# A change to a kernel

A Trainium2 kernel in raw Bass. Each change is traced through the code before it is run; then its result is given, and at the end why.

## The inputs

From the reference program:

~~~python
kernel_name = 'mk_perceiver_d1_seqx_r4_c825d0'
~~~

The reference program's inputs, by name, type and shape:

~~~text
x: float32 [32, 32, 1024]
ctx_4096: float32 [32, 257, 1024]
L0_xattn_Wq: float32 [1024, 1024]
L0_xattn_Wk: float32 [1024, 256]
L0_xattn_Wv: float32 [1024, 256]
L0_xattn_Wo: float32 [1024, 1024]
L0_attn_eta: float32 [1]
L0_ffn_gate_w: float32 [1024, 8]
L0_ffn_expert_w: float32 [8, 1024, 1024]
~~~

## The kernel

This version passes the check below. Parts that the changes do not touch are left out, as marked.

~~~python
from contextlib import ExitStack
import concourse.bass as bass
from concourse import mybir
ALU = mybir.AluOpType
ACT = mybir.ActivationFunctionType
AXX = mybir.AxisListType.X
F32 = mybir.dt.float32
F32R = mybir.dt.float32r
U32 = mybir.dt.uint32
I32 = mybir.dt.int32
P = 128
B = 32
SQ = 32
SK = 257
D = 1024
KC = D // P
NH, NG, DH = 32, 8, 32
REP = NH // NG
KV = NG * DH
NT = B * SQ // P
BT = P // SQ
SCALE = DH ** -0.5
EPS = 1e-5
E = 8
SKP = SK + 1
PASSES = ((0, 0), (0, 1), (1, 0))
SLOT = KC * D
SLOT_BYTES = 4 * SLOT
HIGH0, HIGH1, LOW0, LOW1, STAGE = (i * SLOT_BYTES for i in range(5))
EARLY_WO = 3
ROWS_AT = 2 * (2 * NG // 2 * 4 * SKP) + 4 * NG * 2 * P
class Shared:
    def __init__(self, nc, ctx):
        sb = lambda *a: ctx.enter_context(nc.sbuf_tensor(*a))
        self.sem = sem = lambda n: ctx.enter_context(nc.semaphore(n))
        self.ident = sb("ident", [P, P], F32)
        self.base = base = nc.sbuf_base
        sb("shared_map", [P, 4 * SLOT + 4 * D], F32)
        self.at = lambda name, offset, shape, dtype=F32: nc.alloc_sbuf_tensor_at(name, shape, dtype, offset=base + offset)
        self.wkv = [self.at("wkv_" + part, HIGH1 + i * SLOT_BYTES // 2, [P, KC, 2 * KV], F32R) for i, part in enumerate("hl")]
        self.cx = self.at("cx", STAGE, [P, 2, 2, D])
        self.oT = self.at("oT", HIGH0, [P, NT, KC, P])
        place = lambda c: LOW1 + 8 * D * (c + 1) if c < EARLY_WO else LOW1 if c == KC - 1 else HIGH1 + 8 * D * (c - EARLY_WO)
# ... lines 44 to 49 stand in the diff
        self.w = [self.at("w_h", HIGH0, [P, 2 * SLOT], F32R), self.at("w_l", LOW0, [P, 2 * SLOT], F32R)]
        self.banks = [ctx.enter_context(nc.psum_tensor(f"bank{i}", [P, 512], F32)) for i in range(8)]
        self.chunk_loaded = [sem(f"chunk_loaded{c}") for c in range(KC)]
        self.s_done, self.pv_done = sem("s_done"), sem("pv_done")
        self.block = ctx.enter_context(nc.Block(no_gpsimd_drain=True))
        self.cx_loaded = [sem("cx_loaded0"), sem("cx_loaded1")]
def wait_apart(eng, sem, value, passed):
    eng.wait_ge(sem, value)
    if not known(value):
        eng.sem_inc(passed, 1)
def known(t):
    return isinstance(t, int)
class LayerNorm:
    def __init__(self, nc, ctx, sem, name):
        self.stats = ctx.enter_context(nc.sbuf_tensor(name + "_stats", [P, 2, 2, 6], F32))
        self.mean_var = ctx.enter_context(nc.sbuf_tensor(name + "_mean_var", [P, 2, 2], F32))
        self.rstd = ctx.enter_context(nc.sbuf_tensor(name + "_rstd", [P, 2], F32))
        self.var_eps = ctx.enter_context(nc.sbuf_tensor(name + "_var_eps", [P, 2], F32))
        self.minus_half = ctx.enter_context(nc.sbuf_tensor(name + "_minus_half", [P, 1], F32))
        self.eps_added = sem(name + "_eps_added")
        self.stats_ready = sem(name + "_stats_ready")
        self.var_ready = sem(name + "_var_ready")
        self.rstd_ready = sem(name + "_rstd_ready")
    def statistics(self, dve, t, src):
        par = t % 2
        for h in range(2):
            dve.bn_stats(self.stats[:, par, h, :], src[:, h * 512:(h + 1) * 512]).then_inc(self.stats_ready, 1)
        dve.wait_ge(self.stats_ready, 2 * t + 2)
        if t >= 2:
            dve.wait_ge(self.eps_added, t)
        dve.bn_aggr(self.mean_var[:, par, :], self.stats[:, par, :, :].rearrange("p a b -> p (a b)")).then_inc(self.var_ready, 1)
    def normalize(self, dve, t, out, src):
        par = t % 2
        dve.wait_ge(self.rstd_ready, t + 1)
        return dve.tensor_scalar(out, src, self.mean_var[:, par, 0:1], self.rstd[:, par:par + 1], ALU.subtract, ALU.mult)
    def start_gpsimd(self, pool):
        pool.memset(self.minus_half[:, :], -0.5).then_inc(self.eps_added, 1)
        pool.wait_ge(self.eps_added, 1)
    def on_gpsimd(self, pool, t):
        par = t % 2
        pool.wait_ge(self.var_ready, t + 1)
        pool.tensor_scalar(self.var_eps[:, par:par + 1], self.mean_var[:, par, 1:2], EPS, None, ALU.add).then_inc(self.eps_added, 1)
        pool.wait_ge(self.eps_added, t + 2)
        pool.tensor_tensor(self.rstd[:, par:par + 1], self.var_eps[:, par:par + 1], self.minus_half[:, :], ALU.pow).then_inc(self.rstd_ready, 1)
GT = 256
NQ = B * SQ // GT
GB = GT // SQ
UNITS = KC // 2
def context_rows(context, b):
    return context[b:b + 1, 0:2 * P, :].rearrange("o (p a) n -> p (o a n)", a=2)
def cat_index(s):
    j, g = s // 4, s % 4
    return 2 * g + j
def slot_cols(s):
    return slice(s * DH, (s + 1) * DH)
# ... lines 105 to 113 stand in the diff
        sem, block = sh.sem, sh.block
        ident, banks, wkv, cx, oT, wo_s, chunk_loaded, cx_loaded = (
            sh.ident, sh.banks, sh.wkv, sh.cx, sh.oT, sh.wo, sh.chunk_loaded, sh.cx_loaded)
        half = SLOT_BYTES // 2
        KB = 1024
        wq_raw = sh.at("wq_raw", HIGH0, [P, KC, D])
        wq_s = [sh.at("wq_h", LOW0, [P, KC, D], F32R), sh.at("wq_l", LOW1, [P, KC, D], F32R)]
        wkv_raw = sh.at("wkv_raw", STAGE, [P, KC, 2 * KV])
        qs = [[sh.at(f"q{g}_{part}", HIGH0 + (2 * g + i) * half // 2, [P, GB, KC, SQ], F32R) for i, part in enumerate("hl")] for g in range(2)]
        extra = (nc.sbuf_base + 31) // 32 * 32 - sh.base
        sb("attend_map", [P, 53 * KB // 4], F32)
        xT = [[sh.at(f"xT{g}_{part}", extra + (2 * g + i) * 8 * KB, [P, KC, GT], F32R) for i, part in enumerate("hl")] for g in range(2)]
        x_in = sh.at("x_in", extra + 32 * KB, [P, 2, D])
        xn = sh.at("xn", extra + 40 * KB, [P, 2, D])
        clT = [sh.at("clT_" + part, extra + i * 4 * KB, [P, KC, P], F32R) for i, part in enumerate("hl")]
        heads_bytes = 4 * NG * SKP
        last_at, other_at = extra, extra + ROWS_AT
        kcat = [sh.at(f"kcat{i}", at, [P, 4 * 2, SKP], F32R) for i, at in enumerate((other_at, last_at))]
        prob = [sh.at(f"prob{i}", at + heads_bytes, [P, NG, SKP]) for i, at in enumerate((other_at, last_at))]
        pT = sh.at("pT", extra + 2 * heads_bytes, [P, NG, 2 * P])
        qcat = sh.at("qcat", extra + ROWS_AT + 2 * heads_bytes, [P, 2, NG, REP * SQ], F32R)
        assert extra == STAGE + 16 * D and ROWS_AT == 2 * heads_bytes + 8 * KB
        v_sb = sh.at("v_sb", extra + 16 * 8 * SKP + 16 * KB, [P, 2, 2, KV])
        cl = sh.at("cl", extra + 48 * KB, [B, D])
        cT = [sh.at("cT_" + part, LOW0 + i * half, [P, 2, KC, 2 * P], F32R) for i, part in enumerate("hl")]
        late = (nc.sbuf_base + 31) // 32 * 32 - sh.base
        sb("late_map", [P, 4 * SKP + 8], F32)
        zeros = sh.at("zeros", late, [P, 512])
        kT = [sh.at("kT_" + part, at, [P, 2, 2, SKP], F32R) for at, part in zip((LOW1, late), "hl")]
        wo_from = [LOW1 + 8 * D * (c + 1) + 4 * D for c in range(EARLY_WO)] + [LOW0, LOW0 + 4 * D, LOW0 + half, LOW0 + half + 4 * D, LOW1 + 4 * D]
        wo_raw = [sh.at(f"wo_raw{c}", at, [P, D]) for c, at in enumerate(wo_from)]
        kvl = sb("kvl", [B, 2 * KV], F32)
        kl = [sb("kl_" + part, [P, 2, B], F32R) for part in "hl"]
        vl = sb("vl", [P, 2, KV], F32)
        plT = sb("plT", [P, P], F32)
# ... lines 149 to 152 left out
        xT_ps = lambda t: banks[6:8] if t == 1 else banks[0:2]
        warm_ps = banks[5]
        q_ps = lambda n: banks[2 + n % 6]
        kvl_ps, klT_ps = banks[7], banks[6]
        cT_ps, k_ps, v_ps, s_ps = banks[0:2], banks[2], banks[3], banks[4:6]
        turn_ps, last_ps = banks[6][:, 0:2 * P], banks[6][0:NG, 2 * P:3 * P]
        o_ps = banks[7]
# ... lines 160 to 176 left out
        cT_done, cT_h_ready, cT_l_ready = sem("cT_done"), sem("cT_h_ready"), sem("cT_l_ready")
        k_done, kT_h_ready, kT_l_ready, klast_ready = sem("k_done"), sem("kT_h_ready"), sem("kT_l_ready"), sem("klast_ready")
        v_done, v_copied = sem("v_done"), sem("v_copied")
# ... lines 180 to 194 left out
        def _(sp):
# ... lines 196 to 199 left out
            def store_q(g):
                sp.wait_ge(q_l_ready, 2 * UNITS * (g + 1))
                for part in range(2):
                    sp.dma_start(q_dram[part, g * GB:(g + 1) * GB].rearrange("b p n -> p b n"),
                                 qs[g % 2][part][:, :, :, :].rearrange("p b m q -> p b (m q)").bitcast(F32)).then_inc(q_stored[g % 2], 16)
            load_x(0)
            load_x(1)
            for c in range(KC):
                sp.dma_start(wq_raw[:, c, :], wq[c * P:(c + 1) * P, :]).then_inc(chunk_loaded[c], 16)
            load_x(2)
            load_x(3)
            sp.dma_start(cl[:, :], context[:, 2 * P, :]).then_inc(cl_loaded, 16)
            for n, w in enumerate((wk, wv)):
                sp.dma_start(wkv_raw[:, :, n * KV:(n + 1) * KV], w.rearrange("(c p) n -> p c n", p=P)).then_inc(wkv_loaded[n], 16)
            sp.wait_ge(zeros_ready, 1)
            sp.dma_start(vlast_dram.rearrange("b s n -> (b s n)").rearrange("(p n) -> p n", p=P), zeros[:, :]).then_inc(vl_zeroed, 16)
            load_x(4)
            load_x(5)
            store_q(0)
            load_x(6)
            load_x(7)
            store_q(1)
            sp.wait_ge(wkv_l_ready, KC)
            for b in range(2):
                sp.dma_start(cx[:, b, :, :].rearrange("p a n -> p (a n)"), context_rows(context, b)).then_inc(cx_loaded[b], 16)
            store_q(2)
            store_q(3)
            sp.wait_ge(vl_zeroed, 16)
            sp.wait_ge(kvl_copied, 1)
            for s in range(NG):
                sp.dma_start(vlast_dram[:, s, slot_cols(s)], kvl[:, KV + s * DH:KV + (s + 1) * DH]).then_inc(vl_placed, 16)
            def load_wo(c):
                sp.dma_start(wo_raw[c][:, :], wo[c * P:(c + 1) * P, :]).then_inc(chunk_loaded[c], 16)
            for b in range(B):
                par = b % 2
# ... lines 235 to 240 stand in the diff
                sp.wait_ge(klast_ready, 2 * b + 2)
                for part, ready in enumerate((kT_h_ready, kT_l_ready)):
                    sp.wait_ge(ready, b + 1)
                    sp.dma_start(k_dram[part, par], kT[part][:, par, :, :].rearrange("p j n -> p (j n)").bitcast(F32)).then_inc(k_stored[part], 16)
                if b >= 2:
                    sp.wait_ge(s_done, NG * (b - 1))
                for part in range(2):
                    sp.wait_ge(k_stored[part], 16 * b + 16)
# ... lines 249 to 257 stand in the diff
            sp.wait_ge(cT_done, 4 * B)
            for t in range(2):
                sp.dma_start(sh.x_in2[:, t, :], x[t * P:(t + 1) * P, :]).then_inc(sh.x2_loaded[t], 16)
        @block.gpsimd
        def _(pool):
            pool.memset(ident[:, :], 0.0).then_inc(ident_zero, 1)
            pool.wait_ge(ident_zero, 1)
            pool.affine_select(out=ident[:, :], in_=ident[:, :], compare_op=ALU.not_equal, fill=1.0, base=0,
                               pattern=[[-1, P]], channel_multiplier=1).then_inc(ident_ready, 1)
            norm.start_gpsimd(pool)
            for t in range(2):
                norm.on_gpsimd(pool, t)
            pool.wait_ge(xn_ready, 2)
            pool.memset(zeros[:, :], 0.0).then_inc(zeros_ready, 1)
            pool.memset(vl[:, :, :], 0.0).then_inc(pads_ready, 1)
            pool.memset(plT[:, :], 0.0).then_inc(pads_ready, 1)
            for t in range(2, NT):
                norm.on_gpsimd(pool, t)
            pool.wait_ge(q_done, 3 * UNITS)
            for part in range(2):
                pool.memset(clT[part][:, :, :].bitcast(F32), 0.0).then_inc(clT_zeroed, 1)
            pool.wait_ge(q_done, 4 * UNITS)
            pool.wait_ge(vl_zeroed, 16)
            for part in range(2):
                pool.memset(kT[part][:, :, :, SK:SKP].bitcast(F32), 0.0).then_inc(pads_ready, 1)
            pool.wait_ge(xT_done, 2 * NT)
            pool.wait_ge(kl_l_ready, 1)
            def load_qcat(b):
                par, g = b % 2, b // GB
                if b >= 2:
                    pool.wait_ge(s_done, NG * (b - 1))
                pool.wait_ge(q_stored[g % 2], 32 * (g // 2) + 32)
                for c in range(4):
                    pool.dma_start(qcat[c * DH:(c + 1) * DH, par, :, :].rearrange("d (g j) n -> d g (j n)", g=4).bitcast(F32),
                                   q_dram[c // 2, b].rearrange("(g d) n -> d g n", g=4)).then_inc(qcat_loaded[par], 16)
# ... lines 293 to 313 left out
        def _(act):
            def x_high(t):
# ... lines 316 to 318 left out
                for h in range(2):
                    act.wait_ge(xT_done, 2 * t + h + 1)
                    act.activation(xT[g % 2][0][:, 4 * h:4 * h + 4, t % 2 * P:(t % 2 + 1) * P],
                                   xT_ps(t)[h][:, :].rearrange("p (k n) -> p k n", n=P), ACT.Copy).then_inc(xT_h_ready, 1)
            def wq_high(*chunks):
                for c in chunks:
                    act.wait_ge(chunk_loaded[c], 16)
                    act.activation(wq_s[0][:, c, :], wq_raw[:, c, :], ACT.Copy).then_inc(wq_h_ready, 1)
            def wkv_high(*chunks):
                for n in range(2):
                    act.wait_ge(wkv_loaded[n], 16)
                for c in chunks:
                    act.activation(wkv[0][:, c, :], wkv_raw[:, c, :], ACT.Copy).then_inc(wkv_h_ready, 1)
            def q_high(g, *units):
                if g >= 2:
                    act.wait_ge(q_stored[g % 2], 32 * (g // 2))
                for u in units:
                    act.wait_ge(q_done, UNITS * g + u + 1)
                    act.activation(qs[g % 2][0][:, :, 2 * u:2 * u + 2, :].rearrange("p b m q -> p m b q"),
                                   q_ps(UNITS * g + u)[:, :].rearrange("p (m b q) -> p m b q", m=2, q=SQ), ACT.Copy, scale=SCALE).then_inc(q_h_ready, 1)
            def context_high(b, m):
                if b >= 2:
                    act.wait_ge(v_done, b - 1)
                act.wait_ge(cT_done, 4 * b + m + 1)
                act.activation(cT[0][:, b % 2, 2 * m:2 * m + 2, :].rearrange("p a n -> p (a n)"), cT_ps[m % 2][:, :], ACT.Copy).then_inc(cT_h_ready, 1)
# ... lines 344 to 366 left out
            act.activation(clT[0][:, :, 0:B], xT_ps(0)[0][:, 0:KC * B].rearrange("p (k b) -> p k b", b=B), ACT.Copy).then_inc(clT_h_ready, 1)
# ... lines 368 to 371 left out
            act.activation(kvl[:, :], kvl_ps[0:B, :], ACT.Copy).then_inc(kvl_copied, 1)
            act.wait_ge(klT_done, 1)
            act.activation(kl[0][:, :, :].rearrange("p j b -> p (j b)"), klT_ps[:, 0:2 * B], ACT.Copy).then_inc(kl_h_ready, 1)
            context_high(1, 0)
            act.wait_ge(pads_ready, 4)
            for b in range(STEPS):
                project, next_one, heads, rest = stage(b)
                par = b % 2
                for s in range(NG):
                    if next_one and s in (2, 4, 6):
                        context_high(b + 1, s // 2)
                    if s == 0 and 1 <= b and next_one:
                        context_high(b + 1, 0)
                    if heads:
                        act.wait_ge(max_done, NG * (b - 1) + s + 1)
                        act.activation(prob[1 - par][:, s, 0:SK], s_ps[s % 2][:, 0:SK], ACT.Exp, bias=nmax[:, 1 - par, s:s + 1],
                                       accum_out=sums[:, 1 - par, s:s + 1]).then_inc(exp_done, 1)
                    if s == 2 and project:
                        if b >= 2:
                            act.wait_ge(k_stored[0], 16 * b - 16)
                        act.wait_ge(k_done, b + 1)
                        act.activation(kT[0][:, par, :, 0:2 * P], k_ps[:, :].rearrange("p (j n) -> p j n", j=2), ACT.Copy).then_inc(kT_h_ready, 1)
                    i = (s - 2) % NG
                    a = b - 2 if s < 2 else b - 1
                    if i in turned_by_scalar(a) and (rest if s < 2 else heads):
                        copy_turned(act, act.copy, a, i)
                        if i == 7:
                            act.activation(plT[0:NG, :], last_ps, ACT.Copy).then_inc(turn_copied, 1)
                    if s == 3 and rest:
                        act.wait_ge(pv_done, b - 1)
                        act.activation(oT[:, (b - 2) // BT, :, (b - 2) % BT * SQ:((b - 2) % BT + 1) * SQ],
                                       o_ps[:, 0:2 * P].rearrange("p (m q) -> p m q", q=SQ), ACT.Copy).then_inc(o_copied, 1)
                    if s == 6 and project:
                        if b >= 2:
                            act.wait_ge(pv_done, b - 1)
                        act.wait_ge(v_done, b + 1)
                        act.activation(v_sb[:, par, :, :].rearrange("p a n -> p (a n)"), v_ps[:, :], ACT.Copy).then_inc(v_copied, 1)
                    for c in range(KC):
                        if wo_step(c) == (b, s):
                            if c >= EARLY_WO:
                                act.wait_ge(v_done, B)
                            if c == KC - 1:
# ... lines 414 to 423 stand in the diff
                dve.wait_ge(x_loaded[t % 2], t // 2 * 16 + 16)
                norm.statistics(dve, t, x_in[:, t % 2, :])
            def normalized(t):
                if t >= 2:
                    dve.wait_ge(xT_done, 2 * t - 2)
                norm.normalize(dve, t, xn[:, t % 2, :], x_in[:, t % 2, :]).then_inc(xn_ready, 1)
            def x_low(t):
                g = t // 2
                for h in range(2):
                    dve.wait_ge(xT_h_ready, 2 * t + h + 1)
                    rows = (slice(None), slice(4 * h, 4 * h + 4), slice(t % 2 * P, (t % 2 + 1) * P))
                    dve.tensor_tensor(xT[g % 2][1][rows], xT_ps(t)[h][:, :].rearrange("p (k n) -> p k n", n=P),
                                      xT[g % 2][0][rows].bitcast(F32), ALU.subtract).then_inc(xT_l_ready, 1)
            def wq_low(*chunks):
                for c in chunks:
                    dve.wait_ge(wq_h_ready, c + 1)
                    dve.tensor_tensor(wq_s[1][:, c, :], wq_raw[:, c, :], wq_s[0][:, c, :].bitcast(F32), ALU.subtract).then_inc(wq_ready, 1)
            def wkv_low(*chunks):
                for c in chunks:
                    dve.wait_ge(wkv_h_ready, c + 1)
                    dve.tensor_tensor(wkv[1][:, c, :], wkv_raw[:, c, :], wkv[0][:, c, :].bitcast(F32), ALU.subtract).then_inc(wkv_l_ready, 1)
            def q_low(g, *units):
                if g >= 2:
                    dve.wait_ge(q_stored[g % 2], 32 * (g // 2))
                for u in units:
                    dve.wait_ge(q_h_ready, UNITS * g + u + 1)
                    for m in range(2):
                        dve.scalar_tensor_tensor(out=qs[g % 2][1][:, :, 2 * u + m, :],
                                                 in0=q_ps(UNITS * g + u)[:, m * GT:(m + 1) * GT].rearrange("p (b q) -> p b q", q=SQ),
                                                 scalar=SCALE, in1=qs[g % 2][0][:, :, 2 * u + m, :].bitcast(F32),
                                                 op0=ALU.mult, op1=ALU.subtract).then_inc(q_l_ready, 1)
            def context_low(b, m):
                dve.wait_ge(cT_h_ready, 4 * b + m + 1)
                high = cT[0][:, b % 2, 2 * m:2 * m + 2, :].rearrange("p a n -> p (a n)").bitcast(F32)
                dve.tensor_tensor(cT[1][:, b % 2, 2 * m:2 * m + 2, :].rearrange("p a n -> p (a n)"), cT_ps[m % 2][:, :],
                                  high, ALU.subtract).then_inc(cT_l_ready, 1)
# ... lines 460 to 501 left out
            dve.tensor_tensor(clT[1][:, :, 0:B], xT_ps(0)[0][:, 0:KC * B].rearrange("p (k b) -> p k b", b=B),
                              clT[0][:, :, 0:B].bitcast(F32), ALU.subtract).then_inc(clT_l_ready, 1)
# ... lines 504 to 506 left out
            dve.wait_ge(kl_h_ready, 1)
            dve.tensor_tensor(kl[1][:, :, :].rearrange("p j b -> p (j b)"), klT_ps[:, 0:2 * B],
                              kl[0][:, :, :].rearrange("p j b -> p (j b)").bitcast(F32), ALU.subtract).then_inc(kl_l_ready, 1)
            context_low(1, 0)
            def normalize(a, i):
                dve.wait_ge(exp_done, NG * a + i + 1)
                dve.reciprocal(rsums[:, i:i + 1], sums[:, a % 2, i:i + 1]).then_inc(rsum_ready, 1)
                dve.wait_ge(rsum_ready, NG * a + i + 1)
                dve.tensor_scalar(prob[a % 2][:, i, 0:SK], prob[a % 2][:, i, 0:SK], rsums[:, i:i + 1], None, ALU.mult).then_inc(prob_ready, 1)
            for b in range(STEPS):
                project, next_one, heads, rest = stage(b)
                par = b % 2
                for s in range(NG):
                    if heads:
                        dve.wait_ge(s_done, NG * (b - 1) + s + 1)
                        dve.reduce_max(nmax[:, 1 - par, s:s + 1], s_ps[s % 2][:, 0:SK], AXX, negate=True).then_inc(max_done, 1)
                    if next_one and s in (2, 4, 6):
                        context_low(b + 1, s // 2)
                    if s == 0 and 1 <= b and next_one:
                        context_low(b + 1, 0)
                    if s == 0 and rest:
                        normalize(b - 2, NG - 1)
                    if s >= 1 and heads:
                        normalize(b - 1, s - 1)
                    i = (s - 2) % NG
                    a = b - 2 if s < 2 else b - 1
                    if s == 2 and project:
                        if b >= 2:
                            dve.wait_ge(k_stored[1], 16 * b - 16)
                        dve.wait_ge(kT_h_ready, b + 1)
                        dve.tensor_tensor(kT[1][:, par, :, 0:2 * P], k_ps[:, :].rearrange("p (j n) -> p j n", j=2),
                                          kT[0][:, par, :, 0:2 * P].bitcast(F32), ALU.subtract).then_inc(kT_l_ready, 1)
                    if i not in turned_by_scalar(a) and (rest if s < 2 else heads):
                        copy_turned(dve, dve.tensor_copy, a, i)
                    for c in range(KC):
# ... lines 542 to 552 stand in the diff
                pe.wait_ge(xn_ready, t + 1)
                for k in range(KC):
                    if k % 4 == 0 and t >= 2:
                        pe.wait_ge(xT_l_ready, 2 * t - 1 + k // 4)
                    o = pe.transpose(xT_ps(t)[k // 4][:, k % 4 * P:(k % 4 + 1) * P], xn[:, t % 2, k * P:(k + 1) * P], ident[:, :])
                    if k % 4 == 3:
                        o.then_inc(xT_done, 1)
            def q_part(g, m, k):
                u = m // 2
                for n, (w, t) in enumerate(PASSES):
                    o = pe.matmul(q_ps(UNITS * g + u)[:, m % 2 * GT:(m % 2 + 1) * GT], wq_s[w][:, k, m * P:(m + 1) * P], xT[g % 2][t][:, k, :],
                                  start=(m % 2 == 0 and k == 0 and n == 0), stop=(m % 2 == 1 and k == KC - 1 and n == 2), skip_group_check=True)
                if m % 2 == 1 and k == KC - 1:
                    o.then_inc(q_done, 1)
            def first_queries(*chunks):
                for k in chunks:
                    pe.wait_ge(wq_ready, k + 1)
                    if k % 4 == 0:
                        pe.wait_ge(xT_l_ready, 3 + k // 4)
                    for m in range(KC):
                        q_part(0, m, k)
            def queries(g, *units):
                pe.wait_ge(xT_l_ready, 4 * g + 4)
                for u in units:
                    n = UNITS * g + u
                    if n >= 6:
                        pe.wait_ge(q_l_ready, 2 * (n - 5))
                    for m in (2 * u, 2 * u + 1):
                        for k in range(KC):
                            q_part(g, m, k)
            def turn_context(b, m):
                if m == 0:
                    pe.wait_ge(cx_loaded[b % 2], 16 * (b // 2) + 16)
                if 4 * b + m >= 2:
                    pe.wait_ge(cT_l_ready, 4 * b + m - 1)
# ... lines 588 to 590 left out
                        o = pe.transpose(cT_ps[m % 2][:, n * P:(n + 1) * P], cx[:, b % 2, a, k * P:(k + 1) * P], ident[:, :])
                o.then_inc(cT_done, 1)
            def keys(b, quarter, first):
                j = quarter // 2
                for k in range(quarter % 2 * 4 + (0 if first else 2), quarter % 2 * 4 + (2 if first else 4)):
                    for n, (w, t) in enumerate(PASSES):
                        o = pe.matmul(k_ps[:, j * 256:(j + 1) * 256], wkv[w][:, k, j * P:(j + 1) * P], cT[t][:, b % 2, k, :],
                                      start=(j == 0 and k == 0 and n == 0), stop=(j == 1 and k == KC - 1 and n == 2), skip_group_check=True)
                if quarter == 3 and not first:
                    o.then_inc(k_done, 1)
            def values(b, quarter, first):
                a = quarter // 2
                for k in range(quarter % 2 * 4 + (0 if first else 2), quarter % 2 * 4 + (2 if first else 4)):
                    for n, (t, w) in enumerate(PASSES):
                        o = pe.matmul(v_ps[:, a * KV:(a + 1) * KV], cT[t][:, b % 2, k, a * P:(a + 1) * P], wkv[w][:, k, KV:2 * KV],
                                      start=(a == 0 and k == 0 and n == 0), stop=(a == 1 and k == KC - 1 and n == 2), skip_group_check=True)
                if quarter == 3 and not first:
                    o.then_inc(v_done, 1)
            def project(b, s, first):
                if s < 2 and b < B:
                    keys(b, s + 2, first)
                elif 2 <= s < 6 and b < B:
                    if s == 2 and first and b >= 1:
                        pe.wait_ge(v_copied, b)
                    values(b, s - 2, first)
                elif s >= 6 and b + 1 < B:
                    if first:
                        pe.wait_ge(cT_l_ready, 4 * (b + 1) + 2 * (s - 6) + 2)
                        if s == 6 and b >= 0:
                            pe.wait_ge(kT_l_ready, b + 1)
                    keys(b + 1, s - 6, first)
            def first_product(k):
                if k == 0:
                    pe.wait_ge(sh.ot_l_ready, 1)
                    pe.wait_ge(cT_l_ready, 4 * B)
# ... lines 626 to 632 stand in the diff
            def turn_prob(a, i):
                pe.wait_ge(prob_ready, NG * a + i + 1)
                if a > 0 or i > 0:
                    pe.wait_ge(turn_copied, copies_before(a, i))
                for c in range(2):
                    o = pe.transpose(turn_ps[:, c * P:(c + 1) * P], prob[a % 2][:, i, c * P:(c + 1) * P], ident[:, :])
                if i == NG - 1:
                    o = pe.transpose(last_ps, prob[a % 2][:, :, SK - 1], ident[:, :])
                o.then_inc(turned, 1)
            def times_values(a):
                pe.wait_ge(turn_copied, copies_before(a + 1, 0))
                pe.wait_ge(v_copied, a + 1)
                pe.wait_ge(vl_loaded[a % 2], 16 * (a // 2) + 16)
                if a >= 1:
                    pe.wait_ge(o_copied, a)
                for j in range(2):
                    for c in range(3):
                        for g in range(4):
                            i = 4 * j + g
                            values_of = v_sb[:, a % 2, c, slot_cols(i)] if c < 2 else vl[:, a % 2, slot_cols(i)]
                            shares = pT[:, i, c * P:(c + 1) * P] if c < 2 else plT[:, :]
                            o = pe.matmul(o_ps[g * DH:(g + 1) * DH, j * P:(j + 1) * P], values_of, shares,
                                          start=(j == 0 and c == 0), stop=(j == 1 and c == 2), skip_group_check=True)
                o.then_inc(pv_done, 1)
            def keep_busy(turns):
                for _ in range(turns):
                    pe.transpose(warm_ps[:, 0:P], ident[:, :], ident[:, :])
            pe.wait_ge(ident_ready, 1)
            keep_busy(38)
            turn_x(0)
            keep_busy(16)
            turn_x(1)
            keep_busy(8)
            first_queries(0, 1, 2, 3, 4)
            turn_x(2)
# ... lines 668 to 744 left out
def finish(nc, sh, x, eta, gate, expert_w, out, n_dram, slot_dram):
    with ExitStack() as ctx:
        work = nc.sbuf_base - sh.base
        assert work == STAGE + 16 * D
        ctx.enter_context(nc.sbuf_tensor("work", [P, ROWS_AT // 4 + 4 * D], F32))
        sb = lambda *a: ctx.enter_context(nc.sbuf_tensor(*a))
        sem, block = sh.sem, sh.block
        ident, banks, oT, wo_s, w, chunk_loaded = sh.ident, sh.banks, sh.oT, sh.wo, sh.w, sh.chunk_loaded
        x_in, acc = sh.x_in2, sh.at("acc", STAGE, [P, 2, D])
        x2, y, x3, n = (sh.at(name, STAGE + 8 * D * (i + 1), [P, 2, D]) for i, name in enumerate(("x2", "y", "x3", "n")))
        raw = sh.at("raw", STAGE + 8 * D, [P, KC, D])
        first_raw = [sh.at("expert0_raw", LOW0, [P, KC, D]), sh.at("expert1_raw", LOW1, [P, KC, D])]
        ot, gT = sh.ot, sh.rows
        xg = sb("xg", [P, 2, D], F32)
# ... lines 759 to 785 left out
        before = sb("before", [P, E], F32)
# ... lines 787 to 807 left out
        o_ps, t_ps, r_ps, g_ps, e_ps = banks[0:2], banks[2:4], banks[4:6], banks[6], banks[7]
        y_ps = [banks[0:2], banks[4:6]]
# ... lines 810 to 812 left out
        ot_h_ready, ot_l_ready, xo_done = sh.ot_h_ready, sh.ot_l_ready, sh.xo_done
# ... lines 814 to 859 left out
        def _(sp):
# ... lines 861 to 875 left out
            sp.wait_ge(xo_done, 2)
            for c in range(KC):
                load_first(0, c)
            for t in range(NT + 2):
# ... lines 880 to 886 left out
                if t == NT:
                    sp.wait_ge(xo_done, 2 * NT)
# ... lines 889 to 1024 left out
                load_idx(i + 3, (place + 3) % 4).then_inc(idx_loaded, 16)
                scatter(i, place)
            used = pool.value_load(tiles[0:1, 4, 0:1], min_val=E - 1, max_val=MT)
            every_scatter = [pool.value_load(tiles[0:1, 7 + p, 0:1], min_val=16, max_val=16 * MT) for p in range(2)]
            planned_tiles(pool, step)
            pool.wait_ge(idx_loaded, used * 16 + 16 * 3)
            for p in range(2):
                pool.wait_ge(xg_loaded[p], every_scatter[p] + 16)
                pool.wait_ge(written[p], every_scatter[p])
        @block.scalar
        def _(act):
            def ot_high(t):
                if t >= 2:
                    act.wait_ge(xo_done, 2 * t - 2)
                act.activation(ot[0][:, t % 2, :, :], oT[:, t, :, :], ACT.Copy).then_inc(ot_h_ready, 1)
            def copy_y(t):
                if t >= 1:
                    act.wait_ge(g_done, t)
                for h in range(2):
                    act.wait_ge(t_done, 2 * t + h + 1)
                    act.activation(yT[:, 4 * h:4 * h + 4, :, 0:SQ], t_ps[h][:, :].rearrange("p (k b q) -> p k b q", k=4, q=SQ),
                                   ACT.Copy).then_inc(t_copied, 1)
            def exp_gap(t):
                act.wait_ge(gap_ready, t + 1)
                act.wait_ge(rstd3_ready, t + 1)
                act.activation(egap[:, :], gap[:, :], ACT.Exp, scale=rstd3[:, 0:1]).then_inc(egap_ready, 1)
            def normalize_n(t):
                if t >= 2:
                    act.wait_ge(x3_stored[t % 2], 32 * (t // 2))
                act.wait_ge(shift3_ready, t + 1)
                act.activation(n[:, t % 2, :], x3[:, t % 2, :], ACT.Identity, bias=shift3[:, 0:1], scale=rstd3[:, 0:1]).then_inc(n_ready, 1)
            def shares(t):
                act.wait_ge(low_ready, t + 1)
                act.activation(prob[:, :], g_ps[:, 0:SQ], ACT.Exp, bias=low[:, 0:1], scale=-1.0,
                               accum_out=psum_row[:, :]).then_inc(prob_ready, 1)
# ... lines 1060 to 1065 stand in the diff
                    act.wait_ge(chunk_loaded[c], 48 + 16 * e)
                    act.activation(w[0][:, e * SLOT + c * D:e * SLOT + (c + 1) * D], first_raw[e][:, c, :], ACT.Copy).then_inc(w_h_ready, 1)
            def rows_high(i, par):
                if known(i) and i < 2:
                    act.wait_ge(xo_done, 2 * NT - 2 + 2 * i)
                else:
                    act.wait_ge(y_done, 2 * i - 2)
                for h in range(2):
                    act.wait_ge(gT_done, 2 * i + h + 1)
                    act.activation(gT[0][:, par, h * 512:(h + 1) * 512], t_ps[h][:, :], ACT.Copy).then_inc(gT_h_ready, 1)
            def scale_rows(i, place, h):
                if known(i) and i < 2:
                    act.wait_ge(consts, 16)
                    act.wait_ge(x2_ready, 2 * NT - 2 + 2 * i)
                else:
                    act.wait_ge(written[place % 2], 8 * (i - place % 2))
                act.wait_ge(y_done, 2 * i + h + 1)
                act.activation(acc[:, place % 2, h * 512:(h + 1) * 512], y_ps[place % 2][h][:, :], ACT.Identity, bias=zero8[:, 0:1],
                               scale=idx[:, place, 1:2].bitcast(F32)).then_inc(acc_ready, 1)
            for t in range(NT + 2):
                if 1 <= t and t + 1 < NT:
                    ot_high(t + 1)
                if 1 <= t < NT:
                    first_high(0, t - 1)
                if t == NT - 1:
                    first_high(0, NT - 1)
                if t == NT:
                    rows_high(0, 0)
                if on(t, 1):
                    copy_y(t - 1)
                if on(t, 2):
                    exp_gap(t - 2)
                    normalize_n(t - 2)
                if on(t, 1):
                    shares(t - 1)
# ... lines 1101 to 1112 left out
            def split_high(e, slot, half):
                for c in range(half * KC // 2, (half + 1) * KC // 2):
                    act.wait_ge(chunk_loaded[c], 16 * e + 48)
                    act.activation(w[0][:, bass.ds(slot + c * D, D)], raw[:, c, :], ACT.Copy).then_inc(w_h_ready, 1)
# ... lines 1117 to 1130 left out
        def _(dve):
            def ot_low(t):
                dve.wait_ge(ot_h_ready, t + 1)
                dve.tensor_tensor(ot[1][:, t % 2, :, :], oT[:, t, :, :], ot[0][:, t % 2, :, :].bitcast(F32), ALU.subtract).then_inc(ot_l_ready, 1)
            def add_x(t, h):
# ... lines 1136 to 1140 left out
                dve.wait_ge(xo_done, 2 * t + h + 1)
# ... lines 1142 to 1151 left out
            def normalize_y(t):
                par = t % 2
                dve.wait_ge(rstd2_ready, t + 1)
                dve.tensor_scalar(y[:, par, :], x2[:, par, :], mean_var2[:, 0:1], rstd2[:, 0:1], ALU.subtract, ALU.mult).then_inc(y_ready, 1)
# ... lines 1156 to 1176 left out
            def route_tile(t):
# ... lines 1178 to 1185 left out
                dve.tensor_tensor(gap[:, :], top[:, 1:2], top[:, 0:1], ALU.subtract).then_inc(gap_ready, 1)
# ... lines 1187 to 1225 left out
            def first_low(e, *chunks):
                for c in chunks:
                    high, rest = (part[:, e * SLOT + c * D:e * SLOT + (c + 1) * D] for part in w)
                    dve.wait_ge(w_h_ready, KC * e + c + 1)
                    dve.tensor_tensor(rest, first_raw[e][:, c, :], high.bitcast(F32), ALU.subtract).then_inc(w_l_ready, 1)
# ... lines 1231 to 1237 left out
            def rows_low(i, par):
                for h in range(2):
                    dve.wait_ge(gT_h_ready, 2 * i + h + 1)
                    dve.tensor_tensor(gT[1][:, par, h * 512:(h + 1) * 512], t_ps[h][:, :],
                                      gT[0][:, par, h * 512:(h + 1) * 512].bitcast(F32), ALU.subtract).then_inc(gT_l_ready, 1)
# ... lines 1243 to 1284 left out
            then(dve.tensor_tensor(begin[:, :], first[:, :], n_tiles[:, :], ALU.subtract),
# ... lines 1286 to 1296 left out
            then(dve.tensor_tensor(number[:, :], tile_iota[:, :], opened[:, :], ALU.subtract),
# ... lines 1298 to 1311 left out
            def split_lows(e, slot, half):
                for c in range(half * KC // 2, (half + 1) * KC // 2):
                    dve.wait_ge(w_h_ready, KC * e + c + 1)
                    dve.tensor_tensor(w[1][:, bass.ds(slot + c * D, D)], raw[:, c, :],
                                      w[0][:, bass.ds(slot + c * D, D)].bitcast(F32), ALU.subtract).then_inc(w_l_ready, 1)
# ... lines 1317 to 1326 left out
        def _(pe):
            def product(t, unit):
                h = unit // 4
                if unit == 0:
                    pe.wait_ge(ot_l_ready, t + 1)
                if unit % 4 == 0 and t >= 1:
                    pe.wait_ge(x2_ready, 2 * t - 1 + h)
                for k in range(unit % 4 * 2, unit % 4 * 2 + 2):
                    for m, (a, b) in enumerate(PASSES):
                        o = pe.matmul(o_ps[h][:, :], ot[a][:, t % 2, k, :], wo_s[b][k][:, h * 512:(h + 1) * 512],
                                      start=(k == 0 and m == 0), stop=(k == KC - 1 and m == 2))
                if unit % 4 == 3:
                    o.then_inc(xo_done, 1)
# ... lines 1340 to 1393 left out
            def fixed_products(i, h, passes, chunks):
                for k in chunks:
                    for m in passes:
                        a, b = PASSES[m]
                        o = pe.matmul(y_ps[i % 2][h][:, :], gT[a][:, i % 2, k * P:(k + 1) * P],
                                      w[b][:, i % 2 * SLOT + k * D + h * 512:i % 2 * SLOT + k * D + (h + 1) * 512],
# ... lines 1400 to 1462 left out
            def step(i, place):
# ... lines 1464 to 1469 left out
                for unit in range(KC):
# ... lines 1471 to 1473 left out
                    for k in range(unit % 4 * 2, unit % 4 * 2 + 2):
                        for m, (a, b) in enumerate(PASSES):
                            o = pe.matmul(y_ps[par][h][:, :], gT[a][:, par, k * P:(k + 1) * P],
                                          w[b][:, bass.ds(slot_at + (k * D + h * 512), 512)],
# ... lines 1478 to 1481 left out
def program(nc, x, context, wq, wk, wv, wo, eta, gate, expert_w, out):
# ... lines 1483 to 1486 left out
    n_dram = scratch("n_scratch", [B * SQ, D], F32)
    slot_dram = scratch("slot_scratch", [ROWS, 2], I32)
    with ExitStack() as ctx:
        sh = Shared(nc, ctx)
        attend(nc, sh, x, wq, wk, wv, wo, context, q_dram, k_dram, vlast_dram)
        finish(nc, sh, x, eta, gate, expert_w, out, n_dram, slot_dram)
def kernel(**inputs):
# ... lines 1494 to 1498 left out
    arrays = {
        "x": np.asarray(inputs["x"]).reshape(B * SQ, D),
        "context": np.asarray(inputs["ctx_4096"]),
        "wq": np.ascontiguousarray(np.asarray(wq).reshape(D, 2, 4, REP, DH).transpose(0, 1, 3, 2, 4).reshape(D, D)),
        "wk": np.asarray(inputs["L0_xattn_Wk"]),
        "wv": np.asarray(inputs["L0_xattn_Wv"]),
        "wo": np.ascontiguousarray(np.asarray(wo).reshape(2, 4, REP, DH, D).transpose(0, 2, 1, 3, 4).reshape(D, D)),
# ... lines 1506 to 1511 left out
    out = nc.dram_tensor("out_x", (B * SQ, D), F32, kind="ExternalOutput").ap()
    program(nc, *args, out)
    r = run(nc, [{f"in_{k}": a for k, a in arrays.items()}], core_ids=[0])
    return r.results[0]["out_x"].reshape(B, SQ, D)
~~~

## The check

Each version is built for the chip and then run in the instruction-level simulator with its race detector on. The run must end, and the outputs must be finite and agree with the reference within bounds. A version can fail by a data race, a semaphore race, a deadlock, NaN or inf, wrong values, a read of memory that it has not written, or a refusal by the build. The simulator fills memory that was never written with NaN and refuses most reads of bytes that still belong to an earlier tile.

## Change 1, to the kernel above

~~~diff
--- before.py
+++ after.py
@@ -44,6 +44,7 @@
         self.wo = [[self.at(f"wo_{part}{c}", place(c) + i * 4 * D, [P, D], F32R) for c in range(KC)] for i, part in enumerate("hl")]
         self.rows = [self.at("rows_" + part, STAGE + 16 * D + ROWS_AT + i * 8 * D, [P, 2, D], F32R) for i, part in enumerate("hl")]
         self.ot = [part[:, :, :].rearrange("p a (c n) -> p a c n", n=P) for part in self.rows]
+        self.ot_first = [self.at("ot_first_h", STAGE + 12 * D, [P, KC, P], F32R), self.at("ot_first_l", HIGH0, [P, KC, P], F32R)]
         self.x_in2 = self.at("x_in2", STAGE, [P, 2, D])
         self.x2_loaded = [sem("x2_loaded0"), sem("x2_loaded1")]
         self.ot_h_ready, self.ot_l_ready, self.xo_done = sem("ot_h_ready"), sem("ot_l_ready"), sem("xo_done")
@@ -105,9 +106,9 @@
 def turned_by_scalar(a):
     return (1, 3, 4, 6, 7) if a == B - 1 else (1, 4, 7)
 def wo_step(c):
-    return ((B - 2, 2), (B - 2, 6), (B - 1, 2), (B, 4), (B, 6), (B + 1, 0), (B + 1, 1), (B + 1, 2))[c]
+    return ((B - 2, 2), (B - 2, 6), (B - 1, 2), (B - 1, 7), (B, 1), (B, 3), (B, 4), (B, 6))[c]
 def product_step(c):
-    return ((B, 3), (B, 4), (B, 5), (B, 6), (B + 1, 0), (B + 1, 1), (B + 1, 2), (B + 1, 3))[c]
+    return ((B, 0), (B, 1), (B, 3), (B, 4), (B, 5), (B, 6), (B, 7), (B + 1, 1))[c]
 def attend(nc, sh, x, wq, wk, wv, wo, context, q_dram, k_dram, vlast_dram):
     with ExitStack() as ctx:
         sb = lambda *a: ctx.enter_context(nc.sbuf_tensor(*a))
@@ -235,6 +236,10 @@
                 if b == B - 4:
                     for c in range(EARLY_WO):
                         load_wo(c)
+                if b == B - 1:
+                    sp.wait_ge(v_done, B - 1)
+                    for c in range(EARLY_WO, KC - 1):
+                        load_wo(c)
                 if b + 2 < B:
                     sp.wait_ge(cT_done, 4 * b + 4)
                     sp.dma_start(cx[:, par, :, :].rearrange("p a n -> p (a n)"), context_rows(context, b + 2)).then_inc(cx_loaded[par], 16)
@@ -249,9 +254,6 @@
                     for c in (part, part + 2):
                         sp.dma_start(kcat[par][c * DH:(c + 1) * DH, :, :].rearrange("d (g j) n -> d g (j n)", g=4).bitcast(F32),
                                      k_dram[part, par].rearrange("(g d) n -> d g n", g=4)).then_inc(kcat_loaded[par], 16)
-            sp.wait_ge(v_done, B - 1)
-            for c in range(EARLY_WO, KC - 1):
-                load_wo(c)
             for part in range(2):
                 sp.wait_ge(k_stored[part], 16 * B)
             load_wo(KC - 1)
@@ -414,10 +416,12 @@
                                 act.wait_ge(k_stored[0], 16 * B)
                             act.wait_ge(chunk_loaded[c], 32)
                             act.activation(wo_s[0][c][:, :], wo_raw[c][:, :], ACT.Copy).then_inc(wo_h_ready, 1)
-                    if (b, s) in ((B, 1), (B + 1, 4)):
-                        t = b - B
+                    if (b, s) == (B - 1, 4):
+                        act.wait_ge(cT_done, 4 * B)
+                        act.activation(sh.ot_first[0][:, :, :], oT[:, 0, :, :], ACT.Copy).then_inc(sh.ot_h_ready, 1)
+                    if (b, s) == (B + 1, 0):
                         act.wait_ge(s_done, NG * (B - 1))
-                        act.activation(sh.ot[0][:, t, :, :], oT[:, t, :, :], ACT.Copy).then_inc(sh.ot_h_ready, 1)
+                        act.activation(sh.ot[0][:, 1, :, :], oT[:, 1, :, :], ACT.Copy).then_inc(sh.ot_h_ready, 1)
         @block.vector
         def _(dve):
             def statistics(t):
@@ -542,11 +546,13 @@
                         if wo_step(c) == (b, s - 1):
                             dve.wait_ge(wo_h_ready, c + 1)
                             dve.tensor_tensor(wo_s[1][c][:, :], wo_raw[c][:, :], wo_s[0][c][:, :].bitcast(F32), ALU.subtract).then_inc(wo_l_ready, 1)
-                    if (b, s) in ((B, 2), (B + 1, 4)):
-                        t = b - B
+                    if (b, s) == (B - 1, 5):
+                        dve.wait_ge(sh.ot_h_ready, 1)
+                        dve.tensor_tensor(sh.ot_first[1][:, :, :], oT[:, 0, :, :], sh.ot_first[0][:, :, :].bitcast(F32), ALU.subtract).then_inc(sh.ot_l_ready, 1)
+                    if (b, s) == (B + 1, 0):
                         dve.wait_ge(turned, NG * (B - 1))
-                        dve.wait_ge(sh.ot_h_ready, t + 1)
-                        dve.tensor_tensor(sh.ot[1][:, t, :, :], oT[:, t, :, :], sh.ot[0][:, t, :, :].bitcast(F32), ALU.subtract).then_inc(sh.ot_l_ready, 1)
+                        dve.wait_ge(sh.ot_h_ready, 2)
+                        dve.tensor_tensor(sh.ot[1][:, 1, :, :], oT[:, 1, :, :], sh.ot[0][:, 1, :, :].bitcast(F32), ALU.subtract).then_inc(sh.ot_l_ready, 1)
         @block.tensor
         def _(pe):
             def turn_x(t):
@@ -626,7 +632,7 @@
                 pe.wait_ge(wo_l_ready, k + 1)
                 for h in range(2):
                     for m, (a, b) in enumerate(PASSES):
-                        o = pe.matmul(banks[h][:, :], sh.ot[a][:, 0, k, :], wo_s[b][k][:, h * 512:(h + 1) * 512],
+                        o = pe.matmul(banks[h][:, :], sh.ot_first[a][:, k, :], wo_s[b][k][:, h * 512:(h + 1) * 512],
                                       start=(k == 0 and m == 0), stop=(k == KC - 1 and m == 2))
                     if k == KC - 1:
                         o.then_inc(sh.xo_done, 1)
@@ -1060,6 +1066,8 @@
             def first_high(e, *chunks):
                 for c in chunks:
                     if e == 0:
+                        if c == 0:
+                            act.wait_ge(xo_done, 2)
                         act.wait_ge(ot_l_ready, c + 1)
                     else:
                         act.wait_ge(xo_done, 2 * NT)
~~~

### Trace

1. Hunks in order.
 - `ot_first`: two new names, high at STAGE+12*D and low at HIGH0, each [P, 8, 128] fp32r, 4 KiB per partition.
 - `wo_step`: chunks 3 to 7 move to (B-1,7), (B,1), (B,3), (B,4), (B,6). `product_step`: all eight move earlier.
 - SP: the loads of `wo` chunks 3 to 6 move into the batch loop at b == B-1, behind `v_done` B-1; the old block after the loop goes.
 - ACT: the tile-0 high split moves to (B-1,4) into `ot_first[0]`; tile 1 moves to (B+1,0).
 - DVE: the tile-0 low split moves to (B-1,5) into `ot_first[1]`; tile 1 moves to (B+1,0).
 - PE: `first_product` reads `ot_first`.
 - `first_high`: chunk 0 also waits `xo_done` 2.

2. Places of `ot_first`. SLOT_BYTES is 32 KiB, so HIGH0=0, HIGH1=32K, LOW0=64K, LOW1=96K, STAGE=128K. The high part covers STAGE+12K to +16K, which is `cx[:, 1, 1, :]`. The low part covers HIGH0+0 to +4K, which is `oT[:, 0]` exactly, so the DVE subtract runs in place with equal element order.

3. Does the ACT write at (31,4) meet a live `cx` row? The last user of `cx` parity 1 is the transpose of batch 31, and `act.wait_ge(cT_done, 4 * B)` needs all 128 increments. In step 30 `context_high(b + 1, s // 2)` already consumes m=1,2,3 of batch 31, so the count comes without ACT's step 31. `x_in2` covers STAGE to +8K, clear of it. Closed by that wait.

4. Is `oT[:, 0]` complete and ordered? Batches 0 to 3 are copied by ACT in steps 2 to 5 with `o_copied`. PE's `times_values` waits `o_copied` a before later transposes raise `cT_done`, so the `cT_done` wait orders these writes before the ACT read. DVE waits `ot_h_ready` 1 before it overwrites, so ACT's read is finished too.

5. Who later touches the two places? `x2[:, 1]` in `finish` lies at STAGE+12K; `add_x` waits `xo_done` 2t+h+1, at least 3 for t=1, after PE's reads for tile 0. `first_high(0, 0)` writes `w[0]` at HIGH0; its new `act.wait_ge(xo_done, 2)` covers PE's reads of `ot_first[1]`. Closed by these waits.

6. Tile 1 at (33,0). `sh.ot[0][:, 1]` lies at extra+ROWS_AT+4096 to 8192, inside `kcat0` (8256 bytes). Its last reader is batch 30, covered by `s_done` 8*31=248. `sh.ot[1][:, 1]` lies at +12288 to 16384, inside `prob0`; the last reader is `turn_prob(30, 7)`, covered by `turned` 248. Both stand.

7. The moved SP loads. `wo_raw` 3 to 6 lie at LOW0, +4K, +16K, +20K, that is `cT` parity 0, high and low. The last batch there is 30, and `v_done` 31 means its values, and its keys before them, are done. Could that wait hold up SP in a cycle? `values(30, ...)` runs in PE step 30, and `kcat` of batch 29, which that step scores, is loaded in SP's iteration 29. No dependence on SP's iteration 31 appears. Closed.

8. The ACT half of `wo`, for each c.
 - c=0 at (30,2), 1 at (30,6), 2 at (31,2), 3 at (31,7), 4 at (32,1), 5 at (32,3), 6 at (32,4), 7 at (32,6).
 - ACT's line is `if wo_step(c) == (b, s):`, with s in 0..7, so each fires once and `wo_h_ready` reaches 8.
 - For c >= 3 the write falls on HIGH1, over `wkv`; `act.wait_ge(v_done, B)` covers it, and ACT has already waited `v_done` 32 at (31,6).
 - Chunk 7 at LOW1 waits `k_stored[0]` 512 and `chunk_loaded[7]`, which SP raises only after both parts are stored.

9. The DVE half of `wo`. The line is `if wo_step(c) == (b, s - 1):` inside `for s in range(NG)`, with NG = 8. It therefore fires at s = step + 1.
 - c=0: (30,3). c=1: (30,7). c=2: (31,3).
 - c=3: s - 1 = 7 needs s = 8 in step 31. The range ends at s = 7, where s - 1 = 6. At (32,0) the pair is (32,-1), not (31,7). It never fires.
 - c=4: (32,2). c=5: (32,4). c=6: (32,5). c=7: (32,7).
 In the old tuple the s values were 2, 6, 2, 4, 6, 0, 1, 2, so none reached 7; the new 7 is the only one out of reach.

10. Can something else supply chunk 3's low part? The diff prints lines 542 to 552 of the DVE body, immediately after `for c in range(KC):` and up to `@block.tensor`, so no later DVE code in that loop is hidden. The increment `wo_l_ready` stands on that one `tensor_tensor`. Its total is therefore 7 instead of 8.

11. Effect on PE. `pe.wait_ge(wo_l_ready, k + 1)` in `first_product(k)`:
 - k=0,1,2 pass with 3 after (31,3).
 - k=3 wants 4. The fourth increment is chunk 4's at (32,2), so the wait passes on the wrong chunk. PE then reads `wo_s[1][3]` at HIGH1+4K, whose bytes still hold `wkv` high values: finite, stale, but written long before.
 - k=4 waits 5 (chunk 5), k=5 waits 6 (chunk 6), k=6 waits 7 (chunk 7).
 - k=7 at (33,1) waits 8. No increment is left.

12. Does DVE or ACT stall before that? DVE's `dve.wait_ge(wo_h_ready, c + 1)` for c=4 wants 5, which ACT gives. DVE's tile-1 split at (33,0) waits `ot_h_ready` 2, given by ACT at (33,0). Both reach the end of attend. PE is the one that stays, so `xo_done` never reaches 1.

13. What else waits then? In `finish`, SP's `sp.wait_ge(xo_done, 2)` and the new `xo_done` 2 of ACT's `first_high(0, 0)` can never be met either. Neither can release PE, since only DVE raises `wo_l_ready`.

14. Could another failure come first? PSUM banks 0 and 1 are entered behind `pe.wait_ge(cT_l_ready, 4 * B)`, after ACT and DVE have read them. The stale read at k=3 touches bytes already written and ordered, giving finite wrong sums that no output check sees before the run ends. The call of `first_product` by `product_step` is left out, but `if k == KC - 1` raising `xo_done` shows that k=7 is expected.

15. Weighing. The placements, the reuse of `cx` and `oT`, and the moved loads hold by named waits. The fault is chunk 3's step at s = 7 against DVE's `s - 1`: its low part is never made, and `wo_l_ready` stops at 7 on every schedule. The stale weights would be wrong values, but the eighth wait never ends, so the forecast is a hang.

Verdict before the run: it deadlocks (chance of passing: 3 in 100).

### Result

The version read memory that it had not written, or went out of bounds.

~~~text
RuntimeError: Attempt to read data for sbuf tensor wo_l3_64 (id: 23) accessed memory that's potentially conflicting with
  - wkv_h_49 (line 39, 
~~~

## Trying a fix

Steps 9 and 11 found this fault: `wo_s[1][3]`, the message's wo_l3_64, is never written, so its read meets bytes of wkv_h_49 (line 39); the message is cut there. Chunk 3 needs a step with s at most 6; `(B, 0)` keeps the chunk order.

~~~diff
--- before.py
+++ after.py
@@ -107,5 +107,5 @@
     return (1, 3, 4, 6, 7) if a == B - 1 else (1, 4, 7)
 def wo_step(c):
-    return ((B - 2, 2), (B - 2, 6), (B - 1, 2), (B - 1, 7), (B, 1), (B, 3), (B, 4), (B, 6))[c]
+    return ((B - 2, 2), (B - 2, 6), (B - 1, 2), (B, 0), (B, 1), (B, 3), (B, 4), (B, 6))[c]
 def product_step(c):
     return ((B, 0), (B, 1), (B, 3), (B, 4), (B, 5), (B, 6), (B, 7), (B + 1, 1))[c]
~~~

ACT splits chunk 3 at (32,0) behind `v_done` 32, and DVE subtracts at (32,1), before chunk 4 at (32,2). `wo_l_ready` then counts the chunks in order and reaches 8. Product 3 at (32,4) comes after that. No place or total changes. The remaining risk is the left-out PE call of `product_step`, whose entry (B, 7) would be lost if it also compared a shifted s; that seems unlikely. Chance of passing: 88 in 100.

The patched version passed the check.

The run confirms that chunk 3's missing low part was the fault and that no later one was hidden (the patched version was not run on a chip). It is a cure: DVE now makes the part. The forecast's doubt about `(B, 7)` was a guess at left-out lines. Its "No place or total changes" is too wide: the total of `wo_l_ready` rises from 7 to 8. The patch gives up one step: the high split of chunk 3 moves from (31,7) to (32,0), still earlier than the old (32,4).

## Why change 1 failed

The deciding rule is the check's own: it "refuses most reads of bytes that still belong to an earlier tile". It applies at k=3, before the wait for 8 at k=7. Before the change, DVE matched every entry of `wo_step`, so each low part was written under its own name before PE read it.

A chip would be harmed too: by the code, the product would use stale key/value weights, and the eighth wait would have no increment left to meet it (not run).

The trace in hindsight. Steps 9 and 10 found the real cause. Step 11 also found the read, but described it as "finite, stale, but written long before", and step 14 dismissed it as "finite wrong sums that no output check sees before the run ends". Both assumed that bytes written under `wkv_h` count as written for `wo_l3`. `self.wo` and `self.wkv` are separate `self.at` names over HIGH1, so the k=3 read fails four chunks before the hang at k=7. Step 15 therefore ranked the later fault first.

Step 8 says that for c >= 3 the write falls on HIGH1; for chunk 7 it falls on LOW1, as that step's last bullet has it. Step 12 says "PE is the one that stays, so `xo_done` never reaches 1", which the run never reached. Its "Both reach the end of attend" overlooks ACT's `act.wait_ge(pv_done, b - 1)` at (33,3), which wants 32. If PE calls `times_values(31)` after `first_product(7)`, which rests on left-out lines, ACT would stop there too. The patched version has neither fault.

To carry over. When a step table is retimed, check every consumer that matches it with an offset (`s - 1`) against the loop's range. When a write drops out over aliased names, ask whether the waits still let a read under the new name through. Here chunk 4's increment did, so the check refused the read before the shortfall could hang; had the wait before the read fallen short, the hang would have come first.
